# Zeroing of the padded input borders in a hand-synchronised three-step residual convolution and linear-attention kernel

A Trainium2 kernel in raw Bass, reviewed for correctness before it was run.

## The reference

~~~python
import numpy as np
import jax
import jax.numpy as jnp
def _softmax(x, axis=-1):
    return jax.nn.softmax(x, axis=axis)
def _gelu(x):
    return jax.nn.gelu(x, approximate=True)
def _silu(x):
    return jax.nn.silu(x)
def _sigmoid(x):
    return jax.nn.sigmoid(x)
def _layernorm(x, axis=-1, eps=1e-05):
    m = jnp.mean(x, axis=axis, keepdims=True)
    v = jnp.var(x, axis=axis, keepdims=True)
    return (x - m) / jnp.sqrt(v + eps)
def _scatter_add(tgt, idx, src, axis=0):
    return tgt.at[idx].add(src)
def _segment_sum(src, seg, n):
    return jax.ops.segment_sum(src, seg, n)
kernel_name = 'mk_conv_seq_d2_conv_nchw128_r2_b4e403'
def setup_inputs(seed: int=0):
    np.random.seed(seed)
    _w = jnp.asarray
    def _rec_inputs():
        import jax
        import jax.numpy as jnp
        _gk = jax.random.key(seed)
        x = -0.000125 + 0.9999 * jax.random.normal(jax.random.fold_in(_gk, 1), (16, 64, 64, 64), jnp.float32)
        return x
    x = _rec_inputs()
    def _L0_conv_setup():
        import jax, jax.numpy as jnp
        import numpy as np
        from jax import lax
        H_STEP = 1.0 / 3.0
        N_STEPS = 3
        def _conv(x, w):
            return lax.conv_general_dilated(x, w, window_strides=(1, 1), padding='SAME', dimension_numbers=('NCHW', 'OIHW', 'NCHW'))
        key = jax.random.key(seed)
        ks = jax.random.split(key, 5)
        B, C, H, W = (16, 64, 64, 64)
        fan_in = C * 9
        return {'x': jax.random.normal(ks[0], (B, C, H, W), dtype=jnp.float32), 'w1': jax.random.normal(ks[1], (C, C, 3, 3), dtype=jnp.float32) * (2.0 / fan_in) ** 0.5, 'b1': jax.random.normal(ks[2], (C,), dtype=jnp.float32) * 0.01, 'w2': jax.random.normal(ks[3], (C, C, 3, 3), dtype=jnp.float32) * (2.0 / fan_in) ** 0.5, 'b2': jax.random.normal(ks[4], (C,), dtype=jnp.float32) * 0.01}
    _L0_conv_all = _L0_conv_setup()
    _L0_conv_in = {k: v for k, v in _L0_conv_all.items() if k in ('w1', 'b1', 'w2', 'b2')}
    del _L0_conv_all
    def _L1_conv_setup():
        import jax, jax.numpy as jnp
        import numpy as np
        MIDC = 64
        HEADS = 8
        HEADC = MIDC // HEADS
        EPS = 1e-05
        def _ln(t, w, b):
            m = t.mean(-1, keepdims=True)
            s = jnp.std(t, axis=-1, ddof=1, keepdims=True)
            return w * ((t - m) / (s + EPS)) + b
        key = jax.random.key(seed)
        ks = jax.random.split(key, 8)
        B, C, H, W = (8, MIDC, 128, 128)
        s = 1.0 / np.sqrt(C)
        x = jax.random.normal(ks[0], (B, C, H, W), dtype=jnp.float32)
        qkv_w = jax.random.normal(ks[1], (3 * C, C), dtype=jnp.float32) * s
        o1_w = jax.random.normal(ks[2], (C, C), dtype=jnp.float32) * s
        o2_w = jax.random.normal(ks[3], (C, C), dtype=jnp.float32) * s
        kln_w = 1.0 + 0.1 * jax.random.normal(ks[4], (HEADS, 1, HEADC), dtype=jnp.float32)
        kln_b = 0.1 * jax.random.normal(ks[5], (HEADS, 1, HEADC), dtype=jnp.float32)
        vln_w = 1.0 + 0.1 * jax.random.normal(ks[6], (HEADS, 1, HEADC), dtype=jnp.float32)
        vln_b = 0.1 * jax.random.normal(ks[7], (HEADS, 1, HEADC), dtype=jnp.float32)
        return {'x': x, 'qkv_w': qkv_w, 'o1_w': o1_w, 'o2_w': o2_w, 'kln_w': kln_w, 'kln_b': kln_b, 'vln_w': vln_w, 'vln_b': vln_b}
    _L1_conv_all = _L1_conv_setup()
    _L1_conv_in = {k: v for k, v in _L1_conv_all.items() if k in ('qkv_w', 'o1_w', 'o2_w', 'kln_w', 'kln_b', 'vln_w', 'vln_b')}
    del _L1_conv_all
    return {'x': x, 'L0_conv_w1': _L0_conv_in['w1'], 'L0_conv_b1': _L0_conv_in['b1'], 'L0_conv_w2': _L0_conv_in['w2'], 'L0_conv_b2': _L0_conv_in['b2'], 'L1_conv_qkv_w': _L1_conv_in['qkv_w'], 'L1_conv_o1_w': _L1_conv_in['o1_w'], 'L1_conv_o2_w': _L1_conv_in['o2_w'], 'L1_conv_kln_w': _L1_conv_in['kln_w'], 'L1_conv_kln_b': _L1_conv_in['kln_b'], 'L1_conv_vln_w': _L1_conv_in['vln_w'], 'L1_conv_vln_b': _L1_conv_in['vln_b']}
def reference(x, L0_conv_w1, L0_conv_b1, L0_conv_w2, L0_conv_b2, L1_conv_qkv_w, L1_conv_o1_w, L1_conv_o2_w, L1_conv_kln_w, L1_conv_kln_b, L1_conv_vln_w, L1_conv_vln_b):
    import jax
    import jax.numpy as jnp
    def _L0_conv_ref(x, w1, b1, w2, b2):
        import jax, jax.numpy as jnp
        import numpy as np
        from jax import lax
        H_STEP = 1.0 / 3.0
        N_STEPS = 3
        def _conv(x, w):
            return lax.conv_general_dilated(x, w, window_strides=(1, 1), padding='SAME', dimension_numbers=('NCHW', 'OIHW', 'NCHW'))
        for _ in range(N_STEPS):
            t = jax.nn.relu(_conv(x, w1) + b1[None, :, None, None])
            x = x + H_STEP * (_conv(t, w2) + b2[None, :, None, None])
        return jax.nn.relu(x)
    def _L1_conv_ref(x, qkv_w, o1_w, o2_w, kln_w, kln_b, vln_w, vln_b):
        import jax, jax.numpy as jnp
        import numpy as np
        MIDC = 64
        HEADS = 8
        HEADC = MIDC // HEADS
        EPS = 1e-05
        def _ln(t, w, b):
            m = t.mean(-1, keepdims=True)
            s = jnp.std(t, axis=-1, ddof=1, keepdims=True)
            return w * ((t - m) / (s + EPS)) + b
        B, C, H, W = x.shape
        hc = C // HEADS
        N = H * W
        qkv = jnp.einsum('oc,bchw->bhwo', qkv_w, x)
        qkv = qkv.reshape(B, N, HEADS, 3 * hc).transpose(0, 2, 1, 3)
        q, k, v = jnp.split(qkv, 3, axis=-1)
        k = _ln(k, kln_w, kln_b)
        v = _ln(v, vln_w, vln_b)
        kv = jnp.einsum('bhnd,bhne->bhde', k, v) / N
        o = jnp.einsum('bhnd,bhde->bhne', q, kv)
        o = o.transpose(0, 2, 1, 3).reshape(B, H, W, C).transpose(0, 3, 1, 2)
        ret = o + x
        u = jnp.einsum('oc,bchw->bohw', o1_w, ret)
        u = jax.nn.gelu(u, approximate=False)
        u = jnp.einsum('oc,bchw->bohw', o2_w, u) + x
        return jax.nn.gelu(u, approximate=False)
    def _gn(v, G=32, eps=1e-05):
        B_, C_, H_, W_ = v.shape
        g = v.reshape(B_, G, C_ // G, H_, W_)
        m = jnp.mean(g, axis=(2, 3, 4), keepdims=True)
        s = jnp.var(g, axis=(2, 3, 4), keepdims=True)
        return ((g - m) / jnp.sqrt(s + eps)).reshape(v.shape)
    def _ln_c(v, eps=1e-06):
        m = jnp.mean(v, axis=1, keepdims=True)
        s = jnp.var(v, axis=1, keepdims=True)
        return (v - m) / jnp.sqrt(s + eps)
    def _ln_t(v, eps=1e-05):
        m = jnp.mean(v, axis=-1, keepdims=True)
        s = jnp.var(v, axis=-1, keepdims=True)
        return (v - m) / jnp.sqrt(s + eps)
    def _to_tokens(v):
        B_, C_, H_, W_ = v.shape
        return v.reshape(B_, C_, H_ * W_).transpose(0, 2, 1)
    def _from_tokens(t, like):
        B_, C_, H_, W_ = like.shape
        return t.transpose(0, 2, 1).reshape(B_, C_, H_, W_)
    x = _L0_conv_ref(x, L0_conv_w1, L0_conv_b1, L0_conv_w2, L0_conv_b2)
    x = _L1_conv_ref(x, L1_conv_qkv_w, L1_conv_o1_w, L1_conv_o2_w, L1_conv_kln_w, L1_conv_kln_b, L1_conv_vln_w, L1_conv_vln_b)
    return x
_drawn_inputs = setup_inputs
def setup_inputs(seed=0):
    import zlib
    import numpy as np
    out = dict(_drawn_inputs(seed))
    spreads = {}
    factors = {'L0_conv_b1': 8.0, 'L0_conv_b2': 8.0}
    for name, (base, spread) in spreads.items():
        noise = np.random.default_rng([zlib.crc32(name.encode()), seed]).standard_normal(out[name].shape)
        drawn = base * np.exp(spread * noise) if base else spread * noise
        out[name] = jnp.asarray(drawn.astype(out[name].dtype))
    for name, factor in factors.items():
        out[name] = (out[name] * factor).astype(out[name].dtype)
    return out
~~~

## The kernel before

This version failed with a data race:

~~~text
RaceCondition: Single-core race (core 0)
WRITE(x_hi0) without proper synchronization with prior op WRITE(x_hi0) which is DVE instruction #6, but this WRITE is only synchronized with DVE instructions through #0.
Prior Instruction I-1361 : DVE Memset out=[dt.float32@x_hi0_set:[[2244, 128], [66, 34], [65, 2]]] mode=Const constant=0 
Current Instruction I-1362 : DVE Memset out=[dt.float32@x_hi0_set:[[2244, 128], [2178, 2], [1, 66]]] mode=Const constant=0 
~~~

~~~python
import concourse.bass as bass
from concourse import mybir
from contextlib import ExitStack
F32 = mybir.dt.float32
F32R = mybir.dt.float32r
ALU = mybir.AluOpType
ACT = mybir.ActivationFunctionType
AX = mybir.AxisListType
IMAGES, CH, ROWS, COLS = 16, 64, 64, 64
P = 2 * CH
PAIRS = IMAGES // 2
GROUPS = ROWS // 2
SKEWED = GROUPS + 1
PIX = GROUPS * COLS
STEPS = 3
H_STEP = 1.0 / 3.0
K = 3
PADDED = COLS + 2
BANK = 512
HEADS, HD = 8, 8
KV = 2 * CH
LN_EPS = 1e-5
ONE = CH + 1
BLOCKS = PIX // P
PER_BANK = BANK // (2 * KV)
PROJ = BLOCKS // PER_BANK
PX_BANK = 2 * PER_BANK
TAILS = PIX // BANK
SIZES = ((7, 7, 7, 6, 6), (8, 8, 8, 8))
SLOTS = [(k, k % 2, (k // 2) % 2, k // 4) for k in range(4 * STEPS)]
CHUNKS = [(slot, img, conv, step, sum(SIZES[conv][:n]), size)
          for slot, img, conv, step in SLOTS for n, size in enumerate(SIZES[conv])]
NC = len(CHUNKS)
SLOT_END = [sum(c[0] <= slot for c in CHUNKS) for slot in range(len(SLOTS))]
CONV_BANKS = 3
RING = 4
assert NC % CONV_BANKS == 0
X_SPLIT = {46: (0, 0), 47: (0, 1), 48: (1, 0), 49: (1, 1)}
EARLY = [[] for _ in range(NC)]
LATE = [[] for _ in range(NC)]
for _k in range(PROJ):
    EARLY[SLOT_END[10] + _k // 3].append(("project", 0, _k))
EARLY[52].append(("deviation", 0, 0))
for _k in range(PROJ // 2):
    EARLY[53].append(("normalise", 0, _k))
for _k in range(PROJ):
    if _k >= PROJ // 2:
        LATE[_k // 2 - 2].append(("normalise", 0, _k))
    LATE[max(0, _k // 2 - 1)].append(("outer", 0, _k))
for _k in range(4):
    LATE[3 + _k].append(("fold", 0, _k))
for _k in range(PROJ):
    LATE[3 + _k].append(("project", 1, _k))
LATE[11].append(("deviation", 1, 0))
for _k in range(PROJ):
    LATE[12 + _k // 2].append(("normalise", 1, _k))
for _k in range(PROJ):
    LATE[13 + _k // 2].append(("outer", 1, _k))
for _k in range(4):
    LATE[17 + _k].append(("fold", 1, _k))
for _img, _at in ((0, 12), (1, 21)):
    for _c in range(TAILS):
        LATE[_at + _c].append(("up", _img, _c))
    for _c in range(TAILS):
        LATE[_at + 1 + _c].append(("down", _img, _c))
RING_USES = [s for gap in EARLY + LATE for s in gap if s[0] in ("project", "up", "down")]
assert len(RING_USES) % RING == 0
def i_is(i, value):
    return isinstance(i, int) and i == value
def conv_attention_kernel(nc, x, w1, b1, w2, b2, qkv_w, o1_w, o2_w, kln_w, kln_b, vln_w, vln_b, out):
    x_v = x.rearrange("(i k) c (j p) w -> i k p c j w", k=2, p=2)
    out_v = out.rearrange("(i k) c (j p) w -> i k p c j w", k=2, p=2)
    ctx = ExitStack()
    with ctx:
        def sb(name, shape, dt=F32):
            return ctx.enter_context(nc.sbuf_tensor(name, shape, dt))
        def sem(name):
            return ctx.enter_context(nc.semaphore(name))
        def pair_of(name, shape, dt=F32):
            return [sb(f"{name}{k}", shape, dt) for k in range(2)]
        x_in = pair_of("x_in", [P, GROUPS, COLS])
        x_res = pair_of("x_res", [P, GROUPS, COLS])
        x_hi = pair_of("x_hi", [P, GROUPS + 2, PADDED], F32R)
        x_lo = pair_of("x_lo", [P, GROUPS + 2, PADDED], F32R)
        t_hi = pair_of("t_hi", [P, SKEWED, PADDED], F32R)
        t_lo = pair_of("t_lo", [P, SKEWED, PADDED], F32R)
        drain = [sb(f"drain{k}", [P, BANK]) for k in range(CONV_BANKS)]
        f = pair_of("f", [P, PIX])
        f_hi = pair_of("f_hi", [P, PIX], F32R)
        f_lo = pair_of("f_lo", [P, PIX], F32R)
        kv = sb("kv", [P, BLOCKS * 2 * 2, ONE])
        squares = pair_of("squares", [P, BANK])
        variance = sb("variance", [P, PROJ, BANK // HD])
        rstd = sb("rstd", [P, PROJ, BANK // HD])
        g = pair_of("g", [P, BANK])
        g_hi = pair_of("g_hi", [P, BANK], F32R)
        g_lo = pair_of("g_lo", [P, BANK], F32R)
        y = [sb(f"y{k}", [P, BANK]) for k in range(4)]
        w_hi = sb("w_hi", [P, 2 * 2 * K, P], F32R)
        w_lo = sb("w_lo", [P, 2 * 2 * K, P], F32R)
        kvw_hi = sb("kvw_hi", [P, 2 * KV], F32R)
        kvw_lo = sb("kvw_lo", [P, 2 * KV], F32R)
        gw_hi = sb("gw_hi", [P, P], F32R)
        gw_lo = sb("gw_lo", [P, P], F32R)
        o2_hi = sb("o2_hi", [P, P], F32R)
        o2_lo = sb("o2_lo", [P, P], F32R)
        b1_col = sb("b1_col", [P, 1])
        b2_col = sb("b2_col", [P, 1])
        b2_third = sb("b2_third", [P, 1])
        ident = sb("ident", [P, P])
        ident2 = sb("ident2", [CH, 2, CH])
        head_mask = sb("head_mask", [CH, HEADS, HD])
        k_affine = sb("k_affine", [ONE, CH])
        v_affine = sb("v_affine", [ONE, CH])
        ln_cols = sb("ln_cols", [CH, 2])
        q_w = sb("q_w", [ONE, CH])
        o1_t = sb("o1_t", [CH, CH])
        outer_sb = sb("outer_sb", [ONE, ONE])
        half_affine = sb("half_affine", [ONE, CH])
        kv_head = sb("kv_head", [ONE, CH])
        mix = sb("mix", [CH, 2, CH])
        w_raw = [f[k][0:CH, 0:CH * K * K] for k in range(2)]
        w_taps = [f[k][0:CH, 1024:1024 + K * (K + 2) * CH].rearrange("o (x s c) -> o x s c", x=K, s=K + 2)
                  for k in range(2)]
        kv_rows = squares[0][:, 0:CH]
        kv_rows2 = squares[0][:, 0:2 * CH].rearrange("o (r c) -> o r c", r=2)
        o_rows = squares[1][0:CH, 0:2 * CH].rearrange("o (r c) -> o r c", r=2)
        o1_rows = squares[1][0:CH, 2 * CH:3 * CH]
        kvw_sum = g[0][:, 0:KV // HD]
        kvw_mean = g[0][:, 64:64 + KV // HD]
        kvw_centred = g[1][:, 0:KV]
        banks = [ctx.enter_context(nc.psum_tensor(f"bank{k}", [P, BANK], F32)) for k in range(8)]
        conv_ps = banks[0:CONV_BANKS]
        ring_ps = banks[CONV_BANKS:CONV_BANKS + RING]
        small_ps = banks[7]
        outer_ps = small_ps[0:ONE, 0:ONE]
        half_ps = small_ps[0:ONE, 128:128 + CH]
        head_ps = small_ps[0:CH, 192:192 + CH]
        mix_ps = small_ps[0:CH, 256:256 + CH]
        gw_ps = small_ps[:, 320:320 + CH]
        w_in = [sem(f"w_in{k}") for k in range(2)]
        biases_in = sem("biases_in")
        rest_in = sem("rest_in")
        zeroed = sem("zeroed")
        ident_made = sem("ident_made")
        consts_made = sem("consts_made")
        taps_ready = sem("taps_ready")
        transposed = sem("transposed")
        w_hi_written = sem("w_hi_written")
        setup_step = sem("setup_step")
        weights_split = sem("weights_split")
        conv_ready = sem("conv_ready")
        drained = sem("drained")
        edge_cleared = sem("edge_cleared")
        residual_added = sem("residual_added")
        final_relu = sem("final_relu")
        hi_written = sem("hi_written")
        conv_out = sem("conv_out")
        x_loaded = [[sem(f"x_loaded{k}_{half}") for half in range(2)] for k in range(2)]
        x_hi_split = sem("x_hi_split")
        x_split = sem("x_split")
        proj_ready = sem("proj_ready")
        proj_taken = sem("proj_taken")
        squares_summed = sem("squares_summed")
        std_ready = sem("std_ready")
        std_eps = sem("std_eps")
        rstd_ready = sem("rstd_ready")
        normalised = sem("normalised")
        small_ready = sem("small_ready")
        gw_hi_written = sem("gw_hi_written")
        small_taken = sem("small_taken")
        up_ready = sem("up_ready")
        gelu_done = sem("gelu_done")
        g_hi_written = sem("g_hi_written")
        g_split = sem("g_split")
        down_ready = sem("down_ready")
        down_added = sem("down_added")
        y_ready = sem("y_ready")
        stored = [sem(f"stored{k}") for k in range(4)]
        def w_ps(k, xx):
            return banks[3 + 2 * k + xx // 2][:, 2 * P * (xx % 2):2 * P * (xx % 2 + 1)].rearrange(
                "p (s o) -> p s o", s=2)
        block = ctx.enter_context(nc.Block())
        REST_DMAS = 3 + 3 + 4
        TAPS_AT, TRANSPOSE_AT, SPLIT_AT = {0: 1, 5: 2}, {1: 1, 6: 2}, {2: 1, 8: 2}
        @block.sync
        def _(sp):
            def load_half(i, k, half):
                groups = slice(16 * half, 16 * half + 16)
                for p in range(2):
                    sp.dma_start(x_in[k][CH * p:CH * p + CH, groups, :], x_v[i, k, p][:, groups, :]
                                 ).then_inc(x_loaded[k][half], 16)
            for k in range(2):
                for half in range(2):
                    load_half(0, k, half)
            for k in range(4):
                sp.sem_inc(stored[k], 32)
            def load(i, k):
                sp.wait_ge(conv_out, i * NC + SLOT_END[2 + k])
                for half in range(2):
                    load_half(i + 1, k, half)
            def store(a, k, c):
                sp.wait_ge(y_ready, a * 2 * TAILS + k * TAILS + c + 1)
                for p in range(2):
                    sp.dma_start(out_v[a, k, p][:, c * 8:c * 8 + 8, :],
                                 y[c][CH * p:CH * p + CH, :].rearrange("c (j w) -> c j w", w=COLS)
                                 ).then_inc(stored[c], 16)
            def iteration(i, loads, stores):
                if loads:
                    load(i, 0)
                    load(i, 1)
                if stores:
                    for k in range(2):
                        for c in range(TAILS):
                            store(i - 1, k, c)
            iteration(0, True, False)
            with sp.Fori(1, PAIRS - 1) as i:
                iteration(i, True, True)
            iteration(PAIRS - 1, False, True)
            iteration(PAIRS, False, True)
            for k in range(4):
                sp.wait_ge(stored[k], 32 * (1 + IMAGES))
        @block.gpsimd
        def _(pool):
            nc.gpsimd.memset(ident[:, :], 0.0).then_inc(zeroed, 1)
            pool.wait_ge(zeroed, 1)
            nc.gpsimd.affine_select(out=ident[:, :], in_=ident[:, :], compare_op=ALU.not_equal, fill=1.0,
                                    base=0, pattern=[[-1, P]], channel_multiplier=1).then_inc(ident_made, 1)
            for k in range(2):
                for t in (t_hi, t_lo):
                    nc.gpsimd.memset(t[k][:, :, 0:PADDED:PADDED - 1].bitcast(F32), 0.0).then_inc(consts_made, 1)
            nc.gpsimd.memset(kv[:, :, CH:ONE], 1.0).then_inc(consts_made, 1)
            nc.gpsimd.memset(head_mask[:, :, :], 1.0 / (ROWS * COLS)).then_inc(zeroed, 1)
            pool.wait_ge(zeroed, 2)
            nc.gpsimd.affine_select(out=head_mask[:, :, :], in_=head_mask[:, :, :], compare_op=ALU.is_ge, fill=0.0,
                                    base=0, pattern=[[-HD, HEADS], [0, HD]], channel_multiplier=1).then_inc(zeroed, 1)
            pool.wait_ge(zeroed, 3)
            nc.gpsimd.affine_select(out=head_mask[:, :, :], in_=head_mask[:, :, :], compare_op=ALU.is_ge, fill=0.0,
                                    base=HD - 1, pattern=[[HD, HEADS], [0, HD]], channel_multiplier=-1
                                    ).then_inc(consts_made, 1)
        @block.scalar
        def _(act):
            for k, w in enumerate((w1, w2)):
                act.dma_start(w_raw[k], w.rearrange("o c y x -> o (c y x)")).then_inc(w_in[k], 16)
            for p in range(2):
                act.dma_start(b1_col[CH * p:CH * p + CH, :], b1.rearrange("(c a) -> c a", a=1)).then_inc(biases_in, 16)
                act.dma_start(b2_col[CH * p:CH * p + CH, :], b2.rearrange("(c a) -> c a", a=1)).then_inc(biases_in, 16)
            qkv_v = qkv_w.rearrange("(h t d) c -> t h d c", h=HEADS, t=3)
            for t, rows in enumerate((q_w[0:CH, :], kv_rows[0:CH, :], kv_rows[CH:P, :])):
                act.dma_start(rows, qkv_v[t]).then_inc(rest_in, 16)
            act.dma_start(o1_rows, o1_w).then_inc(rest_in, 16)
            for r in range(2):
                act.dma_start(o_rows[:, r, :], o2_w).then_inc(rest_in, 16)
            for k, (w, b, mat) in enumerate(((kln_w, kln_b, k_affine), (vln_w, vln_b, v_affine))):
                act.dma_start(ln_cols[:, k:k + 1], w.rearrange("h a d -> (h d) a")).then_inc(rest_in, 16)
                act.dma_start(mat[CH:ONE, :], b.rearrange("h a d -> a (h d)")).then_inc(rest_in, 16)
            def split_x_hi(i, k, half):
                groups = slice(16 * half, 16 * half + 16)
                inner = slice(16 * half + 1, 16 * half + 17)
                act.wait_ge(x_loaded[k][half], 32 * (i + 1))
                nc.scalar.activation(x_hi[k][:, inner, 1:COLS + 1], x_in[k][:, groups, :], ACT.Copy
                                     ).then_inc(x_hi_split, 1)
            def split_w_hi(k):
                act.wait_ge(transposed, k + 1)
                for xx in range(K):
                    at = k * 2 * K + xx
                    nc.scalar.activation(w_hi[:, at:at + K + 1:K, :], w_ps(k, xx), ACT.Copy).then_inc(w_hi_written, 1)
            split_w_hi(0)
            for half in range(2):
                split_x_hi(0, 0, half)
            act.wait_ge(biases_in, 16 * 4)
            def set_up(n):
                if n == 0:
                    for half in range(2):
                        split_x_hi(0, 1, half)
                if SPLIT_AT.get(n) == 1:
                    split_w_hi(1)
            def drain_conv(i, n):
                slot, img, conv, step, g0, size = CHUNKS[n]
                act.wait_ge(conv_ready, i * NC + n + 1)
                if not (i_is(i, 0) and n < CONV_BANKS):
                    act.wait_ge(conv_out, i * NC + n - CONV_BANKS + 1)
                to, at = drain[n % CONV_BANKS][:, 0:size * COLS], conv_ps[n % CONV_BANKS][:, 0:size * COLS]
                if conv == 0:
                    nc.scalar.activation(to, at, ACT.Relu, bias=b1_col[:, :]).then_inc(drained, 1)
                else:
                    nc.scalar.activation(to, at, ACT.Identity, bias=b2_third[:, :], scale=H_STEP).then_inc(drained, 1)
            ring = {s: r % RING for r, s in enumerate(RING_USES)}
            def attention(a, steps):
                for s in steps:
                    kind, img, k = s
                    if kind == "project":
                        done = a * 2 * PROJ + img * PROJ + k
                        act.wait_ge(proj_ready, done + 1)
                        if img and k == 0:
                            act.wait_ge(small_ready, a * 10 + 1)
                        ps = ring_ps[ring[s]]
                        nc.scalar.activation(kv[:, 2 * PX_BANK * k:2 * PX_BANK * (k + 1), 0:CH],
                                             ps[:, :].rearrange("p (g c) -> p g c", c=CH), ACT.Copy)
                        if img or k >= 2:
                            act.wait_ge(squares_summed, done - 1)
                        nc.scalar.activation(squares[k % 2][:, :], ps[:, :], ACT.Square).then_inc(proj_taken, 1)
                    elif kind == "deviation":
                        act.wait_ge(squares_summed, a * 2 * PROJ + (img + 1) * PROJ)
                        nc.scalar.activation(rstd[:, :, :], variance[:, :, :], ACT.Sqrt,
                                             scale=1.0 / (HD - 1)).then_inc(std_ready, 1)
                    elif kind == "up":
                        done = a * 2 * TAILS + img * TAILS + k
                        act.wait_ge(up_ready, done + 1)
                        if img or k >= 2:
                            act.wait_ge(g_split, done - 1)
                        nc.scalar.activation(g[k % 2][:, :], ring_ps[ring[s]][:, :], ACT.Gelu).then_inc(gelu_done, 1)
                    elif kind == "down":
                        act.wait_ge(down_added, a * 2 * TAILS + img * TAILS + k + 1)
                        nc.scalar.activation(y[k][:, :], y[k][:, :], ACT.Gelu).then_inc(y_ready, 1)
            def iteration(i, convs, attends, splits, first=False):
                for n in range(NC):
                    if convs:
                        drain_conv(i, n)
                    if first:
                        set_up(n)
                    if attends:
                        attention(i - 1, LATE[n])
                    if convs:
                        attention(i, EARLY[n])
                    if splits and n in X_SPLIT:
                        split_x_hi(i + 1, *X_SPLIT[n])
            iteration(0, convs=True, attends=False, splits=True, first=True)
            with act.Fori(1, PAIRS - 1) as i:
                iteration(i, convs=True, attends=True, splits=True)
            iteration(PAIRS - 1, convs=True, attends=True, splits=False)
            iteration(PAIRS, convs=False, attends=True, splits=False)
        @block.vector
        def _(dve):
            v = nc.vector
            steps = 0
            def link(instruction):
                nonlocal steps
                steps += 1
                instruction.then_inc(setup_step, 1)
                dve.wait_ge(setup_step, steps)
            def taps(k):
                v.memset(w_taps[k][:, :, 0, :], 0.0)
                v.memset(w_taps[k][:, :, K + 1, :], 0.0)
                dve.wait_ge(w_in[k], 16)
                raw = w_raw[k].rearrange("o (c y x) -> o y x c", y=K, x=K)
                for r in range(K):
                    last = v.tensor_copy(w_taps[k][:, :, 1 + r, :], raw[:, r if k == 0 else K - 1 - r, :, :])
                return last
            def split_w_lo(k):
                for xx in range(K):
                    at = k * 2 * K + xx
                    dve.wait_ge(w_hi_written, k * K + xx + 1)
                    last = v.tensor_tensor(w_lo[:, at:at + K + 1:K, :], w_ps(k, xx),
                                           w_hi[:, at:at + K + 1:K, :].bitcast(F32), ALU.subtract)
                return last
            def split_x_lo(i, k, half):
                groups = slice(16 * half, 16 * half + 16)
                inner = slice(16 * half + 1, 16 * half + 17)
                dve.wait_ge(x_hi_split, i * 4 + 2 * k + half + 1)
                v.tensor_tensor(x_lo[k][:, inner, 1:COLS + 1], x_in[k][:, groups, :],
                                x_hi[k][:, inner, 1:COLS + 1].bitcast(F32), ALU.subtract).then_inc(x_split, 1)
            def split_small(hi, lo, value):
                link(v.tensor_copy(hi, value))
                return v.tensor_tensor(lo, value, hi.bitcast(F32), ALU.subtract)
            def set_up(n):
                if n == 0:
                    for half in range(2):
                        split_x_lo(0, 1, half)
                if TAPS_AT.get(n) == 1:
                    dve.wait_ge(biases_in, 16 * 4)
                    link(v.tensor_scalar(b2_third[:, :], b2_col[:, :], H_STEP, None, ALU.mult))
                    taps(1).then_inc(taps_ready, 1)
                if SPLIT_AT.get(n) == 1:
                    split_w_lo(1).then_inc(weights_split, 1)
                if TAPS_AT.get(n) == 2:
                    for w in (kvw_hi, kvw_lo, gw_hi, gw_lo, o2_hi, o2_lo):
                        v.memset(w[:, :].bitcast(F32), 0.0)
                    v.memset(kv_head[CH:ONE, :], 0.0)
                    v.memset(q_w[CH:ONE, :], 0.0)
                    dve.wait_ge(rest_in, 16 * REST_DMAS)
                    v.tensor_copy(kv_rows2[:, 1, :], kv_rows2[:, 0, :])
                    v.tensor_copy(ident2[:, 0, :], ident[0:CH, 0:CH])
                    v.tensor_copy(ident2[:, 1, :], ident[0:CH, 0:CH])
                    v.tensor_scalar(k_affine[0:CH, :], ident[0:CH, 0:CH], ln_cols[:, 0:1], None, ALU.mult)
                    v.tensor_scalar(v_affine[0:CH, :], ident[0:CH, 0:CH], ln_cols[:, 1:2], None, ALU.mult
                                    ).then_inc(taps_ready, 1)
                if SPLIT_AT.get(n) == 2:
                    dve.wait_ge(transposed, 3)
                    heads = banks[7][:, 0:KV].rearrange("p (h d) -> p h d", d=HD)
                    link(v.tensor_reduce(kvw_sum, heads, AX.X, ALU.add))
                    link(v.tensor_scalar(kvw_mean, kvw_sum, 1.0 / HD, None, ALU.mult))
                    link(v.tensor_tensor(kvw_centred.rearrange("p (h d) -> p h d", d=HD), heads,
                                         kvw_mean.rearrange("p (h a) -> p h a", a=1).broadcast_to([P, KV // HD, HD]),
                                         ALU.subtract))
                    for p in range(2):
                        rows = slice(CH * p, CH * p + CH)
                        split_small(kvw_hi[rows, KV * p:KV * p + KV], kvw_lo[rows, KV * p:KV * p + KV],
                                    kvw_centred[rows, :])
                        split_small(o2_hi[rows, CH * p:CH * p + CH], o2_lo[rows, CH * p:CH * p + CH],
                                    banks[7][rows, KV:KV + CH])
                    v.tensor_copy(o1_t[:, :], banks[7][0:CH, KV + CH:KV + 2 * CH]).then_inc(weights_split, 1)
            dve.wait_ge(ident_made, 1)
            taps(0).then_inc(taps_ready, 1)
            for k in range(2):
                for t in (x_hi, x_lo):
                    v.memset(t[k][:, :, 0:PADDED:PADDED - 1].bitcast(F32), 0.0)
                    v.memset(t[k][:, 0:GROUPS + 2:GROUPS + 1, :].bitcast(F32), 0.0)
            split_w_lo(0).then_inc(weights_split, 1)
            for half in range(2):
                split_x_lo(0, 0, half)
            dve.wait_ge(consts_made, 6)
            def take_conv(i, n):
                slot, img, conv, step, g0, size = CHUNKS[n]
                dve.wait_ge(drained, i * NC + n + 1)
                value = drain[n % CONV_BANKS][:, 0:size * COLS].rearrange("p (j w) -> p j w", w=COLS)
                if conv == 0:
                    hi, lo = (t[img][:, g0:g0 + size, 1:COLS + 1] for t in (t_hi, t_lo))
                    before = 2 * sum(c[2] == 0 for c in SLOTS[:slot])
                    c1_slots = 2 * sum(c[2] == 0 for c in SLOTS)
                    if g0 == 0:
                        v.memset(value[CH:P, 0, :], 0.0).then_inc(edge_cleared, 1)
                        dve.wait_ge(edge_cleared, i * c1_slots + before + 1)
                    if g0 + size == SKEWED:
                        v.memset(value[0:CH, size - 1, :], 0.0).then_inc(edge_cleared, 1)
                        dve.wait_ge(edge_cleared, i * c1_slots + before + 2)
                else:
                    before = sum(c[2] for c in CHUNKS[:n])
                    groups = slice(g0, g0 + size)
                    pixels = slice(g0 * COLS, (g0 + size) * COLS)
                    source = (x_in if step == 0 else x_res)[img][:, groups, :]
                    total = x_res[img][:, groups, :] if step < STEPS - 1 else value
                    v.tensor_tensor(total, value, source, ALU.add).then_inc(residual_added, 1)
                    dve.wait_ge(residual_added, i * sum(c[2] for c in CHUNKS) + before + 1)
                    value = total
                    if step == STEPS - 1:
                        value = f[img][:, pixels]
                        v.tensor_scalar(value, drain[n % CONV_BANKS][:, :], 0.0, None, ALU.max).then_inc(final_relu, 1)
                        dve.wait_ge(final_relu, i * 2 * TAILS + img * TAILS + g0 // size + 1)
                        hi, lo = f_hi[img][:, pixels], f_lo[img][:, pixels]
                    else:
                        hi, lo = (t[img][:, g0 + 1:g0 + 1 + size, 1:COLS + 1] for t in (x_hi, x_lo))
                v.tensor_copy(hi, value).then_inc(hi_written, 1)
                dve.wait_ge(hi_written, i * NC + n + 1)
                v.tensor_tensor(lo, value, hi.bitcast(F32), ALU.subtract).then_inc(conv_out, 1)
            ring = {s: r % RING for r, s in enumerate(RING_USES)}
            def attention(a, steps):
                for s in steps:
                    kind, img, k = s
                    bank = a * 2 * PROJ + img * PROJ + k
                    tail = a * 2 * TAILS + img * TAILS + k
                    if kind == "project":
                        dve.wait_ge(proj_taken, bank + 1)
                        v.tensor_reduce(variance[:, k, :], squares[k % 2][:, :].rearrange("p (h d) -> p h d", d=HD),
                                        AX.X, ALU.add).then_inc(squares_summed, 1)
                    elif kind == "deviation":
                        dve.wait_ge(std_ready, a * 2 + img + 1)
                        v.tensor_scalar(rstd[:, :, :], rstd[:, :, :], LN_EPS, None, ALU.add).then_inc(std_eps, 1)
                        dve.wait_ge(std_eps, a * 2 + img + 1)
                        v.reciprocal(rstd[:, :, :], rstd[:, :, :]).then_inc(rstd_ready, 1)
                        dve.wait_ge(rstd_ready, a * 2 + img + 1)
                    elif kind == "normalise":
                        rows = kv[:, 2 * PX_BANK * k:2 * PX_BANK * (k + 1), 0:CH].rearrange("p g (h d) -> p g h d", d=HD)
                        scale = rstd[:, k, :].rearrange("p (g h a) -> p g h a", h=HEADS, a=1)
                        v.tensor_tensor(rows, rows, scale.broadcast_to([P, 2 * PX_BANK, HEADS, HD]), ALU.mult
                                        ).then_inc(normalised, 1)
                    elif kind == "outer" and k == PROJ - 1:
                        dve.wait_ge(small_ready, a * 10 + img * 5 + 1)
                        v.tensor_copy(outer_sb[:, :], outer_ps).then_inc(small_taken, 1)
                    elif kind == "fold":
                        dve.wait_ge(small_ready, a * 10 + img * 5 + k + 2)
                        if k == 0:
                            v.tensor_copy(half_affine[:, :], half_ps).then_inc(small_taken, 1)
                        elif k == 1:
                            v.tensor_tensor(kv_head[0:CH, :], head_ps, head_mask[:, :, :].rearrange("p h d -> p (h d)"),
                                            ALU.mult).then_inc(small_taken, 1)
                        elif k == 2:
                            v.tensor_tensor(mix[:, 0, :], mix_ps, ident2[:, 0, :], ALU.add)
                            v.tensor_tensor(mix[:, 1, :], mix_ps, ident2[:, 1, :], ALU.add).then_inc(small_taken, 1)
                        else:
                            for p in range(2):
                                rows, cols = slice(CH * p, CH * p + CH), slice(CH * p, CH * p + CH)
                                v.tensor_copy(gw_hi[rows, cols], gw_ps[rows, :]).then_inc(gw_hi_written, 1)
                                dve.wait_ge(gw_hi_written, a * 4 + img * 2 + p + 1)
                                low = v.tensor_tensor(gw_lo[rows, cols], gw_ps[rows, :],
                                                      gw_hi[rows, cols].bitcast(F32), ALU.subtract)
                            low.then_inc(small_taken, 1)
                    elif kind == "up":
                        dve.wait_ge(gelu_done, tail + 1)
                        if img or k >= 2:
                            dve.wait_ge(down_ready, tail - 1)
                        v.tensor_copy(g_hi[k % 2][:, :], g[k % 2][:, :]).then_inc(g_hi_written, 1)
                        dve.wait_ge(g_hi_written, tail + 1)
                        v.tensor_tensor(g_lo[k % 2][:, :], g[k % 2][:, :], g_hi[k % 2][:, :].bitcast(F32),
                                        ALU.subtract).then_inc(g_split, 1)
                    elif kind == "down":
                        dve.wait_ge(down_ready, tail + 1)
                        dve.wait_ge(stored[k], 32 * (a * 2 + img + 1))
                        v.tensor_tensor(y[k][:, :], ring_ps[ring[s]][:, :], f[img][:, BANK * k:BANK * (k + 1)],
                                        ALU.add).then_inc(down_added, 1)
            def iteration(i, convs, attends, splits, first=False):
                for n in range(NC):
                    if convs:
                        take_conv(i, n)
                    if first:
                        set_up(n)
                    if attends:
                        attention(i - 1, LATE[n])
                    if convs:
                        attention(i, EARLY[n])
                    if splits and n in X_SPLIT:
                        split_x_lo(i + 1, *X_SPLIT[n])
            iteration(0, convs=True, attends=False, splits=True, first=True)
            with dve.Fori(1, PAIRS - 1) as i:
                iteration(i, convs=True, attends=True, splits=True)
            iteration(PAIRS - 1, convs=True, attends=True, splits=False)
            iteration(PAIRS, convs=False, attends=True, splits=False)
        @block.tensor
        def _(pe):
            mm = nc.tensor.matmul
            def transpose_taps(k):
                pe.wait_ge(taps_ready, k + 1)
                for xx in range(K):
                    for q in range(4):
                        last = nc.tensor.transpose(w_ps(k, xx)[:, q // 2, CH * (q % 2):CH * (q % 2 + 1)],
                                                   w_taps[k][:, xx, q:q + 2, :].rearrange("o s c -> o (s c)"),
                                                   ident[0:CH, 0:CH])
                last.then_inc(transposed, 1)
            def transpose_rest():
                pe.wait_ge(taps_ready, 3)
                nc.tensor.transpose(banks[7][:, 0:KV], kv_rows2.rearrange("o r c -> o (r c)"), ident[:, :])
                nc.tensor.transpose(banks[7][:, KV:KV + CH], o_rows.rearrange("o r c -> o (r c)"), ident[0:CH, 0:CH])
                nc.tensor.transpose(banks[7][0:CH, KV + CH:KV + 2 * CH], o1_rows, ident[0:CH, 0:CH]
                                    ).then_inc(transposed, 1)
            def set_up(n):
                if TRANSPOSE_AT.get(n) == 1:
                    transpose_taps(1)
                if TRANSPOSE_AT.get(n) == 2:
                    transpose_rest()
            transpose_taps(0)
            pe.wait_ge(weights_split, 1)
            def three(ps, lhs, rhs, first, last):
                mm(ps, lhs[0], rhs[0], start=first, stop=False)
                mm(ps, lhs[0], rhs[1], start=False, stop=False)
                return mm(ps, lhs[1], rhs[0], start=False, stop=last)
            def convolve(i, n):
                slot, img, conv, step, g0, size = CHUNKS[n]
                if slot < 2:
                    pe.wait_ge(x_split, i * 4 + 2 * slot + 1 + (g0 + size >= GROUPS // 2))
                elif g0 == 0:
                    if i_is(i, 0) and slot == 2:
                        pe.wait_ge(weights_split, 2)
                    pe.wait_ge(conv_out, i * NC + SLOT_END[slot - 2])
                if not (i_is(i, 0) and n < CONV_BANKS):
                    pe.wait_ge(drained, i * NC + n - CONV_BANKS + 1)
                hi, lo = (x_hi, x_lo) if conv == 0 else (t_hi, t_lo)
                ps = conv_ps[n % CONV_BANKS][:, 0:size * COLS]
                for stack in range(2):
                    for xx in range(K):
                        at = (conv * 2 + (stack if conv == 0 else 1 - stack)) * K + xx
                        groups, cols = slice(g0 + stack, g0 + stack + size), slice(xx, xx + COLS)
                        last = three(ps, (w_hi[:, at, :], w_lo[:, at, :]),
                                     (hi[img][:, groups, cols], lo[img][:, groups, cols]),
                                     stack == 0 and xx == 0, stack == 1 and xx == K - 1)
                last.then_inc(conv_ready, 1)
            ring = {s: r for r, s in enumerate(RING_USES)}
            def ring_free(a, s):
                r = ring[s]
                if r >= RING:
                    kind, img, k = RING_USES[r - RING]
                    if kind == "project":
                        pe.wait_ge(proj_taken, a * 2 * PROJ + img * PROJ + k + 1)
                    elif kind == "up":
                        pe.wait_ge(gelu_done, a * 2 * TAILS + img * TAILS + k + 1)
                    else:
                        pe.wait_ge(down_added, a * 2 * TAILS + img * TAILS + k + 1)
                return ring_ps[r % RING]
            def attention(a, steps):
                for s in steps:
                    kind, img, k = s
                    tail = a * 2 * TAILS + img * TAILS + k
                    if kind == "project":
                        pe.wait_ge(conv_out, a * NC + SLOT_END[9 + img] + k // 2 + 1)
                        if i_is(a, 0) and k == 0:
                            pe.wait_ge(weights_split, 3)
                        ps = ring_free(a, s)
                        for j in range(PER_BANK):
                            at = slice(P * (PER_BANK * k + j), P * (PER_BANK * k + j + 1))
                            to = ps[:, 2 * KV * j:2 * KV * (j + 1)]
                            mm(to, f_hi[img][:, at], kvw_hi[:, :], start=True, stop=False)
                            mm(to, f_hi[img][:, at], kvw_lo[:, :], start=False, stop=False)
                            last = mm(to, f_lo[img][:, at], kvw_hi[:, :], start=False, stop=True)
                        last.then_inc(proj_ready, 1)
                    elif kind == "outer":
                        pe.wait_ge(normalised, a * 2 * PROJ + img * PROJ + k + 1)
                        if img and k == 0:
                            pe.wait_ge(small_taken, a * 10 + 5)
                        for j in range(PX_BANK):
                            at = 2 * (PX_BANK * k + j)
                            last = mm(outer_ps, kv[:, at, :], kv[:, at + 1, :], start=(k == 0 and j == 0),
                                      stop=(k == PROJ - 1 and j == PX_BANK - 1))
                        if k == PROJ - 1:
                            last.then_inc(small_ready, 1)
                    elif kind == "fold":
                        pe.wait_ge(small_taken, a * 10 + img * 5 + k + 1)
                        if k == 0:
                            last = mm(half_ps, outer_sb[:, :], k_affine[:, :], start=True, stop=True)
                        elif k == 1:
                            last = mm(head_ps, half_affine[:, :], v_affine[:, :], start=True, stop=True)
                        elif k == 2:
                            last = mm(mix_ps, kv_head[:, :], q_w[:, :], start=True, stop=True)
                        else:
                            last = mm(gw_ps, mix[:, :, :].rearrange("p r c -> p (r c)"), o1_t[:, :],
                                      start=True, stop=True)
                        last.then_inc(small_ready, 1)
                    elif kind == "up":
                        if k == 0:
                            pe.wait_ge(small_taken, a * 10 + img * 5 + 5)
                        at = slice(BANK * k, BANK * (k + 1))
                        three(ring_free(a, s)[:, :], (gw_hi[:, :], gw_lo[:, :]), (f_hi[img][:, at], f_lo[img][:, at]),
                              True, True).then_inc(up_ready, 1)
                    elif kind == "down":
                        pe.wait_ge(g_split, tail + 1)
                        three(ring_free(a, s)[:, :], (o2_hi[:, :], o2_lo[:, :]), (g_hi[k % 2][:, :], g_lo[k % 2][:, :]),
                              True, True).then_inc(down_ready, 1)
            def iteration(i, convs, attends, splits, first=False):
                for n in range(NC):
                    if convs:
                        convolve(i, n)
                    if first:
                        set_up(n)
                    if attends:
                        attention(i - 1, LATE[n])
                    if convs:
                        attention(i, EARLY[n])
            iteration(0, convs=True, attends=False, splits=True, first=True)
            with pe.Fori(1, PAIRS - 1) as i:
                iteration(i, convs=True, attends=True, splits=True)
            iteration(PAIRS - 1, convs=True, attends=True, splits=False)
            iteration(PAIRS, convs=False, attends=True, splits=False)
_INS = ["x", "L0_conv_w1", "L0_conv_b1", "L0_conv_w2", "L0_conv_b2", "L1_conv_qkv_w", "L1_conv_o1_w", "L1_conv_o2_w",
        "L1_conv_kln_w", "L1_conv_kln_b", "L1_conv_vln_w", "L1_conv_vln_b"]
def kernel(**inputs):
    import numpy as np
    import concourse.bacc as bacc
    from concourse.bass_utils import run_bass_kernel_spmd
    nc = bacc.Bacc("TRN2", target_bir_lowering=False, num_devices=1, dynamic_dma_scratch_size=1024)
    arrays, args = {}, []
    for name in _INS:
        a = np.ascontiguousarray(inputs[name])
        arrays[f"in_{name}"] = a
        args.append(nc.dram_tensor(f"in_{name}", a.shape, mybir.dt.from_np(a.dtype), kind="ExternalInput").ap())
    args.append(nc.dram_tensor("out", (IMAGES, CH, ROWS, COLS), F32, kind="ExternalOutput").ap())
    conv_attention_kernel(nc, *args)
    r = run_bass_kernel_spmd(nc, [arrays], core_ids=[0])
    return r.results[0]["out"]
~~~

## The change

The kernel runs three residual two-convolution steps on pairs of images, with odd and even rows stacked on the two partition halves. It then runs linear attention with a two-layer GELU tail, overlapped with the next pair's convolutions. Each F32R operand is split into high and low parts so that three matmuls approach fp32 accuracy. The change makes the two Vector-engine memsets that clear the padding of `x_hi` and `x_lo` cover separate elements: one takes the two border columns over all rows, the other takes the two border rows between those columns. The padding is still fully zero, with no semaphore needed between the two memsets.

~~~diff
--- before.py
+++ after.py
@@ -404,9 +404,9 @@
             taps(0).then_inc(taps_ready, 1)
             for k in range(2):
                 for t in (x_hi, x_lo):
                     v.memset(t[k][:, :, 0:PADDED:PADDED - 1].bitcast(F32), 0.0)
-                    v.memset(t[k][:, 0:GROUPS + 2:GROUPS + 1, :].bitcast(F32), 0.0)
+                    v.memset(t[k][:, 0:GROUPS + 2:GROUPS + 1, 1:COLS + 1].bitcast(F32), 0.0)
             split_w_lo(0).then_inc(weights_split, 1)
             for half in range(2):
                 split_x_lo(0, 0, half)
             dve.wait_ge(consts_made, 6)
~~~

## The check

The check is the build for the chip, then a run in the instruction-level simulator with its race detector on. The run must end, and the outputs must be finite and agree with the reference within bounds. The ways it can end:

A. it passes
B. a data race: two accesses to the same memory (SBUF, PSUM or DRAM) that nothing orders, a PSUM bank conflict among them
C. a semaphore race: a wait that different increments can meet, or an increment or clear that is not ordered with a wait and can change what the wait sees
D. deadlock or hang: instructions wait on each other for ever, whether the build finds the cycle, the simulator stops, or the run times out
E. NaN or inf turns up in an output or on the way
F. wrong values: finite, but they differ from the reference by more than the check allows
G. a read of memory that was never written or still holds another tile's data, or an access out of bounds
H. the build refuses the kernel: no space, an operand or instruction that the hardware rules do not allow, or a check of the builder such as low-precision accumulation
I. the chip stops the program with an error

## The review, before the run

**The changed memsets.** The first memset covers rows 0..33 at columns 0 and 65, corners included. The second now covers rows 0 and 33 at columns 1..64. They share no element and together fill the border, so no NaN remains. `split_x_hi` on ACT runs unordered with them but writes only rows 1..32, columns 1..64. For these memsets the detector compares exact patterns: the interleaved memsets and copies of `w_taps` ran before the reported pair without complaint. PE is ordered after the memsets by `x_split`.

**Same-engine hazards on DVE.** The old failure shows these count, and everything after the seventh DVE instruction had not yet run.
- `take_conv` waits on its own `edge_cleared`, `residual_added`, `final_relu` and `hi_written` before each dependent read. Per pair these count 12, 24, 8 and 54, matching the multipliers.
- Set-up chains use `link`. The set-up memsets at n=5 are separated from `split_small` at n=8 by the self-waits of later chunks.
- `deviation` waits on `std_eps` and `rstd_ready`. `fold` 3 waits on `gw_hi_written`, `up` on `g_hi_written`.

**Convolution buffers.** `NC` is 54 and `SLOT_END` is 5,10,14,18,23,28,32,36,41,46,50,54.
- `drain` is reused after `conv_out` of n-3, `conv_ps` after `drained` of n-3.
- `x_hi` is refilled at n=46..49, after `conv_ready` 47, so slots 8 and 9 have been read.
- `x_in` is reloaded after slots 2 and 3, its last readers.

**Ring banks 3..6.** There are 32 uses per pair and each use waits for the one four earlier. The first four have no ring wait. Their project step waits for `conv_out` 47 or later, which DVE raises after its LATE[25] reads, and DVE has by then seen the ACT reads. At pair 0 the `w_ps` reads are covered by `weights_split` 3.

**Bank 7.** `small_ready` and `small_taken` alternate five times per image. `outer` for image 1 waits for `a * 10 + 5`; image 0 is ordered through `normalised`.

**kv, squares, rstd.** Image 1 refills `kv` after `small_ready` `a * 10 + 1`. `squares` lags by two through `squares_summed`. `rstd` is rewritten only after all eight sums, which follow the earlier normalises.

**g, y, stores.** `g` waits on `g_split`, and `g_hi` on `down_ready`. `stored` starts at 32 and gains 32 per image, ending at 544 = 32 × 17. Only one store per `y` slot is in flight.

**Deadlock.** LATE steps lie at n≤25 and EARLY steps at n≥50. Every wait names an earlier step or the same step on an engine ahead. SP reaches the stores after `conv_out` 18, before DVE needs image 0's store at n=22.

**Arithmetic.** The tap placement for the skewed grid is right for all four transposes of both convolutions. The zeroed edges are row -1 on the upper partition half and row 64 on the lower half. The 1/4096 factor, the ddof=1 deviation, the 65-row affine folding and the block-diagonal weights match the reference.

**Build.** The earlier version reached the simulator. The only difference is a narrower three-dimensional memset.

**Least trusted place.** `split_w_hi` and `split_w_lo` share a PSUM bank. `w_ps(0, 0)` and `w_ps(0, 1)` both lie in bank 3. After the first `w_hi_written`, DVE reads columns 0..255 while ACT reads columns 256..511 with no order between them. Banks 5's pair for the second weight repeats this. The Trainium skill's "PSUM — Partial Sum Buffer" page says that two engines colliding on one bank and quadrant is an error on the chip even when both only read. The check here is a simulator with a race detector, and a read paired with a read is not a data race by value. If it enforces bank exclusion for reads, it fails here.

Chances: A 0.78, B 0.11, C 0.02, D 0.02, E 0.01, F 0.03, G 0.01, H 0.01, I 0.01.

Forecast: A

## The result

The version failed with a data race.

~~~text
PsumBankConflict: PSUM bank conflict (core 0): DVE READ(bank3) and the earlier Activation READ(bank3) both use PSUM bank 3, partitions 0-31, and nothing orders them: the earlier instruction is Activation instruction #18 and engine DVE is only synchronized with Activation instructions through #17. Two engines may not access one 2048-byte PSUM bank within the same 32-partition quadrant at the same time, reads included and whether or not their bytes overlap (here partitions 0-127 on Activation and 0-127 on DVE): the bank is one single-ported RAM per partition and the hardware does not arbitrate. On trn2 the NEFF runs to completion and NRT reports TRAINIUM_NC_ERROR_TYPE_PSUM_COLLISION (NRT_EXEC_COMPLETED_WITH_ERR, code 1004), a colliding read can return corrupted data and a colliding Activation or DVE write is mostly dropped; measured for every pairing of a PE write, an Activation read or write and a DVE read or write in one block, clean across quadrants and across banks. Order the two with a semaphore wait, or put them on different banks. (neuron-cc's scheduler fences such pairs, in a pass concourse does not run; Tile serializes the accesses to each PSUM bank.)
Prior Instruction I-330 : ACT Activation out=[dt.float32r@w_hi_set+128:[[1536, 128], [384, 2], [1, 128]]] in=[dt.float32@bank3_set+256:[[512, 128], [1, 256]], 0, 1, 0] func=ActivationFunctionType.Copy  update:S[w_hi_written]++1
Current Instruction I-1370 : DVE TensorTensor wait:S[w_hi_written]>=1 out=[dt.float32r@w_lo_set:[[1536, 128], [384, 2], [1, 128]]] in=[dt.float32@bank3_set:[[512, 128], [1, 256]], dt.float32@w_hi_set:[[1536, 128], [384, 2], [1, 128]]] op=AluOpType.subtract 
~~~

## The repair

A later version passed the same check. Against the failing version:

~~~diff
--- before.py
+++ after.py
@@ -177,9 +177,8 @@
         down_added = sem("down_added")
         y_ready = sem("y_ready")
         stored = [sem(f"stored{k}") for k in range(4)]
-        def w_ps(k, xx):
-            return banks[3 + 2 * k + xx // 2][:, 2 * P * (xx % 2):2 * P * (xx % 2 + 1)].rearrange(
-                "p (s o) -> p s o", s=2)
+        def w_ps(xx):
+            return ring_ps[xx][:, 0:2 * P].rearrange("p (s o) -> p s o", s=2)
         block = ctx.enter_context(nc.Block())
         REST_DMAS = 3 + 3 + 4
         TAPS_AT, TRANSPOSE_AT, SPLIT_AT = {0: 1, 5: 2}, {1: 1, 6: 2}, {2: 1, 8: 2}
@@ -264,7 +263,7 @@
                 act.wait_ge(transposed, k + 1)
                 for xx in range(K):
                     at = k * 2 * K + xx
-                    nc.scalar.activation(w_hi[:, at:at + K + 1:K, :], w_ps(k, xx), ACT.Copy).then_inc(w_hi_written, 1)
+                    nc.scalar.activation(w_hi[:, at:at + K + 1:K, :], w_ps(xx), ACT.Copy).then_inc(w_hi_written, 1)
             split_w_hi(0)
             for half in range(2):
                 split_x_hi(0, 0, half)
@@ -351,7 +350,7 @@
                 for xx in range(K):
                     at = k * 2 * K + xx
                     dve.wait_ge(w_hi_written, k * K + xx + 1)
-                    last = v.tensor_tensor(w_lo[:, at:at + K + 1:K, :], w_ps(k, xx),
+                    last = v.tensor_tensor(w_lo[:, at:at + K + 1:K, :], w_ps(xx),
                                            w_hi[:, at:at + K + 1:K, :].bitcast(F32), ALU.subtract)
                 return last
             def split_x_lo(i, k, half):
@@ -522,7 +521,7 @@
                 pe.wait_ge(taps_ready, k + 1)
                 for xx in range(K):
                     for q in range(4):
-                        last = nc.tensor.transpose(w_ps(k, xx)[:, q // 2, CH * (q % 2):CH * (q % 2 + 1)],
+                        last = nc.tensor.transpose(w_ps(xx)[:, q // 2, CH * (q % 2):CH * (q % 2 + 1)],
                                                    w_taps[k][:, xx, q:q + 2, :].rearrange("o s c -> o (s c)"),
                                                    ident[0:CH, 0:CH])
                 last.then_inc(transposed, 1)
~~~

## Why

**The fault.** In the failing version `w_ps` picks `banks[3 + 2 * k + xx // 2]` and the column half `2 * P * (xx % 2)`. With `2 * P` = 256 this gives, for `k` = 0:
- `xx` = 0: bank 3, columns 0..255
- `xx` = 1: bank 3, columns 256..511
- `xx` = 2: bank 4, columns 0..255

Two taps therefore share bank 3 on all 128 partitions.

**The order of events.**
1. ACT runs `split_w_hi(0)`. After `act.wait_ge(transposed, k + 1)` it issues three activations with no wait between them. Each raises `w_hi_written` by 1.
2. DVE runs `split_w_lo(0)`. Its first wait is `dve.wait_ge(w_hi_written, k * K + xx + 1)`, which is 1.
3. That value is met when ACT's `xx` = 0 activation completes. ACT is then free to run `xx` = 1, and DVE starts its own `xx` = 0 subtract.

The message matches. The prior instruction reads `bank3_set+256` and writes `w_hi_set+128`, which is `at` = 1, so `xx` = 1. The current one waits for `S[w_hi_written]>=1`, reads `bank3_set` at offset 0 and writes `w_lo_set` at offset 0, so `xx` = 0. DVE is synchronized with Activation through #17, and the conflicting read is #18.

For `k` = 0 only this first DVE read is exposed. At `xx` = 1 DVE waits for 2, when ACT has finished with bank 3, and ACT's remaining read is in bank 4. By the same formula `k` = 1 puts `xx` = 0 and 1 in bank 5 and would repeat the fault. The run stopped before reaching it.

**The repair.** The line that cures it is `return ring_ps[xx][:, 0:2 * P].rearrange("p (s o) -> p s o", s=2)`. Each tap gets its own bank: 3, 4 and 5. DVE's wait for `k * K + xx + 1` now means that ACT has finished with exactly the bank DVE is about to read, and ACT's later reads are in other banks. This removes the overlap itself, so it is a cure. The hunks in `split_w_hi`, `split_w_lo` and `transpose_taps` only follow the dropped `k` argument.

Both weights now use the same three banks. That is safe because of lines already there:
- `pe.wait_ge(weights_split, 1)` follows `transpose_taps(0)`, so PE refills the banks for `k` = 1 only after DVE's last read for `k` = 0.
- ACT's reads for `k` = 1 wait for `transposed` 2.
- The first `project` step of pair 0 waits for `weights_split` 3.

**Unrelated lines.** The memset change stays in the passing version. It cured the earlier race between the border memsets, and the failing run reports nothing there. The old race had stopped the check earlier on DVE, so the bank conflict was hidden behind it.

**Not settled.** Another cure would be to let DVE wait for `(k + 1) * K` before its first read (not run). Whether the old bank 5 pair would have been reported was also not run.

## On a chip

Yes, it could do harm: the Trainium skill's "PSUM — Partial Sum Buffer" page reports that overlapping ScalarE and VectorE reads of one bank and quadrant raised `PSUM_COLLISION` on every execute measured, ended with status 1004, and mostly returned wrong data to the readers. Here that could corrupt the high or low parts of the first convolution's weights, which every image uses. That the two reads can overlap in time on a chip follows from the code, which leaves them unordered; whether they do was not measured for this kernel.

## The review in hindsight

The review named the cause exactly: `w_ps(0, 0)` and `w_ps(0, 1)` in bank 3, DVE on columns 0..255 and ACT on 256..511 "with no order between them". It then chose A, with only 0.11 on B.

The step that went wrong is "a read paired with a read is not a data race by value". It judged a rule about occupying a single-ported bank by the test for value races. It gave most of its weight to the detector letting two reads pass, although it granted that the kernel fails if the detector "enforces bank exclusion for reads". The page it cited says reads against reads are included, and a PSUM bank conflict counts as case B.

Nothing more was needed from a run to see that the pair is unordered. The wait evaluates to 1 at `k` = 0, `xx` = 0, and the three activations in `split_w_hi` have no wait between them. Having found an unordered pair on one bank and quadrant that the hardware forbids, the review had no line of code that closed the suspicion.

Its reading of the changed memsets was right: they no longer overlap, and no message concerns them.

## What to carry to other kernels

When two engines access PSUM, compare banks and 32-partition quadrants instead of columns, and count two unordered reads as a conflict; the Trainium skill's "PSUM — Partial Sum Buffer" page gives this rule. Where one engine raises a semaphore per sub-tile and another follows one step behind, ask which bank the leader touches next while the follower reads. After a fix to a reported race, review the code that the earlier run never reached, because the check stops at the first fault.
